# A change to a kernel

A Trainium2 kernel in raw Bass. Each change is traced through the code before it is run; then its result is given, and at the end why.

## The inputs

The reference program's inputs, by name, type and shape:

~~~text
L0_attn_x: float32 [8, 512, 256]
L0_attn_Wq: float32 [256, 256]
L0_attn_Wk: float32 [256, 256]
L0_attn_Wv: float32 [256, 256]
L0_attn_Wo: float32 [256, 256]
L0_attn_Wck: float32 [256, 16]
L0_attn_Wcv: float32 [256, 16]
L0_attn_Wg: float32 [16, 3]
L0_attn_bg: float32 [3]
L0_ffn_Wg: float32 [256, 1024]
L0_ffn_bg: float32 [1024]
L0_ffn_Wu: float32 [256, 1024]
L0_ffn_bu: float32 [1024]
L0_ffn_Wd: float32 [1024, 256]
L0_ffn_bd: float32 [256]
L0_ffn_Wq: float32 [256, 512]
L0_ffn_keys: float32 [4, 64, 2, 64]
L0_ffn_down_embed: float32 [1024, 256]
L0_ffn_up_embed: float32 [1024, 256]
~~~

## The kernel

This version passes the check below. Parts that the changes do not touch are left out, as marked.

~~~python
import concourse.bass as bass
from concourse import mybir
from contextlib import ExitStack
F32 = mybir.dt.float32
BF16 = mybir.dt.bfloat16
ALU = mybir.AluOpType
ACT = mybir.ActivationFunctionType
AX = mybir.AxisListType
B, T, C = 8, 512, 256
H, D, BLK = 16, 16, 16
NB = T // BLK
WIN = 32
P = 128
TT = T // P
HG = 4
# ... lines 16 to 27 left out
VW = D + 1
class Signal:
    def __init__(self, sem, per, ahead=False):
        self.sem, self.per, self.ahead = sem, per, ahead
    def at(self, turn, n=None):
        return turn.count(self.per, (self.per if n is None else n) + (self.per if self.ahead else 0))
    def before(self, turn, n=None):
# ... lines 35 to 38 left out
        self.pair, self.offset, self.half, self.index = pair, offset, offset % 2, pair * 2 + offset
# ... lines 40 to 44 left out
class Chain:
# ... lines 46 to 49 left out
    def link(self, ins):
        self.n += 1
        ins.then_inc(self.sem, 1)
        self.eng.wait_ge(self.sem, self.n if self.turn is None else self.turn.count(self.per, self.n))
    def end(self):
        assert self.n == self.per, f"{self.sem}: {self.n} links in a pass, {self.per} declared"
class Banks:
# ... lines 57 to 62 left out
        k, before = self.place(job)
# ... lines 64 to 67 left out
        if turn.step is turn and job in self.front:
# ... lines 69 to 72 left out
    def bank(self, job):
        return self.banks[self.place(job)[0]]
    def wait_free(self, eng, turn, job):
        eng.wait_ge(self.free[self.place(job)[0]], self._value(turn, job))
    def wait_full(self, eng, turn, job):
        eng.wait_ge(self.full[self.place(job)[0]], self._value(turn, job))
    def wait_read(self, eng, turn, job):
        eng.wait_ge(self.free[self.place(job)[0]], self._value(turn, job) + 1)
    def filled(self, job, ins):
        ins.then_inc(self.full[self.place(job)[0]], 1)
    def released(self, job, ins):
        ins.then_inc(self.free[self.place(job)[0]], 1)
# ... lines 85 to 89 left out
def build(nc, x, Wq, Wk, Wv, Wo, Wck, Wcv, Wg, bg, Fg, fbg, Fu, fbu, Fd, fbd, Rq, keys, down, up, out):
# ... lines 91 to 103 left out
    with outer:
        def make(stack):
            def sb(name, shape, dt=F32):
                return stack.enter_context(nc.sbuf_tensor(name, shape, dt))
# ... lines 108 to 112 left out
        sb, ps, sem = make(outer)
        ident = sb("ident", [P, P])
# ... lines 115 to 139 left out
        sb, _, _ = make(projecting)
# ... lines 141 to 148 left out
        with inner:
# ... lines 150 to 172 left out
            def _(sp):
# ... lines 174 to 190 left out
                for dst, src in ((wck, Wck), (wcv, Wcv)):
                    for h in range(8):
                        sp.dma_start(dst[16 * h:16 * h + 16, :, 16 * h:16 * h + 16],
                                     src.rearrange("(j d) e -> d j e", d=D)).then_inc(diag, 16)
# ... lines 195 to 329 left out
        with inner:
# ... lines 331 to 388 left out
            def _(sp):
# ... lines 390 to 405 left out
                def store_parts(n):
                    for a, dst in ((0, s_qs), (1, s_ks)):
                        sp.wait_ge(part_lo.sem, part_lo.at(n, a + 1))
# ... lines 409 to 413 left out
                def step(t, n, after):
                    i = t.index
                    if after:
                        sp.wait_ge(xn_ready.sem, xn_ready.at(t))
# ... lines 418 to 420 left out
                    sp.wait_ge(kc_ready.sem, kc_ready.at(t))
# ... lines 422 to 427 left out
                    sp.wait_ge(gate_ready.sem, gate_ready.at(t))
# ... lines 429 to 435 left out
            def _(pool):
# ... lines 437 to 442 left out
                g.memset(vo[:, :, :, D:VW], 1.0).then_inc(constants, 1)
                pool.sem_inc(armed, 1)
                with pool.Fori(0, B // 2) as w:
                    for half in range(2):
                        t = Turn(w, half)
                        for a in range(2):
                            pool.wait_ge(part_lo.sem, part_lo.before(t, a + 1))
                            pool.wait_ge(part_hi.sem, part_hi.at(t, a + 1))
                            g.tensor_tensor(rem[:, a, :, :], qk[:, half, a, :, :], parts[:, a, 0, :, :],
                                            ALU.subtract).then_inc(rem_hi.sem, 1)
                        for a in range(2):
                            pool.wait_ge(rem_hi.sem, rem_hi.at(t, a + 1))
                            pool.wait_ge(part_mid.sem, part_mid.at(t, a + 1))
# ... lines 456 to 458 left out
            def _(act):
# ... lines 460 to 462 left out
                def deviation(t):
                    act.wait_ge(var_ready.sem, var_ready.at(t))
                    s.activation(std[:, :], mv[:, :, 1], ACT.Sqrt, bias=eps[:, 0:1]).then_inc(std_ready.sem, 1)
                def split(n):
                    act.wait_ge(stored["qf"].sem, stored["qf"].before(n))
                    act.wait_ge(stored["parts"].sem, stored["parts"].before(n))
                    for a, name in ((0, "q"), (1, "k")):
# ... lines 470 to 476 left out
                        s.activation(parts[:, a, 0, :, :], qk[:, n.half, a, :, :], ACT.Copy).then_inc(part_hi.sem, 1)
                    for a in range(2):
                        act.wait_ge(rem_hi.sem, rem_hi.at(n, a + 1))
                        s.activation(parts[:, a, 1, :, :], rem[:, a, :, :], ACT.Copy).then_inc(part_mid.sem, 1)
                def low_parts(n):
                    for a in range(2):
                        act.wait_ge(rem_mid.sem, rem_mid.at(n, a + 1))
                        s.activation(parts[:, a, 2, :, :], rem[:, a, :, :], ACT.Copy).then_inc(part_lo.sem, 1)
# ... lines 485 to 489 left out
                def step(t, n, after):
# ... lines 491 to 497 left out
                    act.wait_ge(gate_in.sem, gate_in.at(t))
                    s.activation(gl[:, :, :], gl[:, :, :], ACT.Exp).then_inc(gate_exp.sem, 1)
# ... lines 500 to 503 left out
            def _(dve):
# ... lines 505 to 519 left out
                def normalize(t):
                    dve.wait_ge(std_ready.sem, std_ready.at(t))
                    cl.link(v.reciprocal(rstd[:, :], std[:, :]))
                    for i in range(TT):
                        v.tensor_scalar(xn[:, i, :], xin[:, t.half, i, :], mv[:, i, 0:1], rstd[:, i:i + 1],
                                        ALU.subtract, ALU.mult).then_inc(xn_ready.sem, 1)
                    cl.end()
# ... lines 527 to 531 left out
                def values(n):
                    dve.wait_ge(stored["v"].sem, stored["v"].before(n))
                    for j in range(2):
                        R.wait_full(dve, n, f"v{j}")
                        for i in range(2):
                            v.tensor_copy(vo[:, 2 * j + i, :, 0:D],
                                          R.bank(f"v{j}")[:, i * C:i * C + C].rearrange("p (h d) -> p h d", h=H))
                        last = v.tensor_copy(vn[:, 2 * j:2 * j + 2, :], R.bank(f"v{j}")[:, :].rearrange("p (i n) -> p i n", i=2))
                        R.released(f"v{j}", last)
# ... lines 541 to 551 left out
                def gates_in(t):
                    ch.start(t)
                    R.wait_full(dve, t, "gt")
                    dve.wait_ge(stored["gt"].sem, stored["gt"].before(t))
                    R.released("gt", v.tensor_tensor(
                        gl[:, :, :], R.bank("gt")[:, 0:16].rearrange("p (i n) -> p i n", i=TT)[:, :, 0:3],
                        bgb[:, None, :].broadcast_to([P, TT, 3]), ALU.add))
                    R.wait_read(dve, t, "gt")
# ... lines 560 to 570 left out
                def gates_out(t):
                    dve.wait_ge(gate_exp.sem, gate_exp.at(t))
# ... lines 573 to 575 left out
                    v.tensor_tensor(gl[:, :, 0], gl[:, :, 0], any_ok[:, :], ALU.mult).then_inc(gate_ready.sem, 1)
# ... lines 577 to 599 left out
            def _(pe):
                mm, tr = nc.tensor.matmul, nc.tensor.transpose
                pe.wait_ge(armed, 1)
                def transposed_tokens(n):
                    for c in range(2):
                        R.wait_free(pe, n, f"x{c}")
                        for i in range(TT):
                            if c == 0:
                                pe.wait_ge(xn_ready.sem, xn_ready.at(n, i + 1))
# ... lines 609 to 639 left out
                def values(n):
                    for j in range(2):
                        R.wait_free(pe, n, f"v{j}")
                        for i in range(2):
                            for c in range(2):
                                last = mm(R.bank(f"v{j}")[:, i * C:i * C + C],
                                          xT[:, n.half, c, (2 * j + i) * P:(2 * j + i + 1) * P],
                                          wv[:, c, :], start=(c == 0), stop=(c == 1))
                        R.filled(f"v{j}", last)
                def gates(t):
                    R.wait_free(pe, t, "gt")
# ... lines 651 to 680 left out
        with inner:
            sb, ps, sem = make(inner)
            SP3 = 96
            qo = sb("qo", [P, 2, HG, T], BF16)
            ko = sb("ko", [P, 2, HG, T], BF16)
            qf = sb("qf", [64, 2, T])
            kc = sb("kc", [64, 2, P])
            vc = sb("vc", [P, 2, HG * D])
            vv = sb("vv", [P, 2, TT, HG, VW])
            gt = sb("gt", [P, 2, TT, 3])
# ... lines 691 to 699 left out
            pcT = sb("pcT", [P, T])
            co = sb("co", [P, TT, HG * D])
            unsel = sb("unsel", [P, TT, HG, NB], BF16)
            bmax = sb("bmax", [P, TT, HG, NB])
            bsel = sb("bsel", [P, TT, HG, NB])
            smax = sb("smax", [P, TT * HG])
            smax_hi = sb("smax_hi", [P, TT * HG], BF16)
            lmax = sb("lmax", [P, HG * TT])
            shift_s = sb("shift_s", [P, TT, HG, NB], BF16)
# ... lines 709 to 720 stand in the diff
            hT = sb("hT", [P, FT, P])
            sim = sb("sim", [P, 2, PH, KEYS])
            t8 = sb("t8", [P, 2, PH, 8])
            marks = sb("marks", [P, 2, PH, KEYS])
            xy = sb("xy", [P, 2, PH, KEYS])
# ... lines 726 to 737 left out
            tw = sb("tw", [P, 2, 512])
            sw = sb("sw", [P, EX])
            cwT = sb("cwT", [P, EX // P, P])
            yo = sb("yo", [P, C])
            q_jobs = ["lc"] + [f"p{h}{k}" for h in range(HG) for k in (3, 0, 1)] + ["m0", "m1"]
# ... lines 743 to 756 stand in the diff
            late_in = [sem("late_in0"), sem("late_in1")]
            N_NEAR, N_PARTS, N_LATE = 3, 12, 4
            S = {}
            for name, per, ahead in (
# ... lines 761 to 767 stand in the diff
                    ("cw_done", 1, 0), ("tw_done", 2, 0), ("st_at", 16, 1), ("st_y", 16, 1)):
                S[name] = Signal(sem(name), per, ahead=bool(ahead))
            armed = sem("armed_u")
            carried = sem("carried")
            key_blocks = sem("key_blocks")
            near_chain, far_chain = sem("near_chain"), sem("far_chain")
            constants = sem("constants_u")
            def need(eng, name, t, n=None):
                eng.wait_ge(S[name].sem, S[name].at(t, n))
            def need_before(eng, name, t, n=None):
                eng.wait_ge(S[name].sem, S[name].before(t, n))
            def done(name, ins):
                ins.then_inc(S[name].sem, 1)
# ... lines 781 to 792 left out
            def _(sp):
                qs, ks = (a.rearrange("b r (g h d) t -> b g r d h t", g=G, d=D) for a in (s_qs, s_ks))
# ... lines 795 to 805 left out
                def load_parts(b, g, half):
                    q, k = row(qs, b)[g], row(ks, b)[g]
                    send([(to[D * n:D * n + D, half, :, :], src[r]) for to, src, parts in ((qo, q, (0, 0, 0, 1, 1, 2)), (ko, k, (0, 1, 2, 0, 1, 0)))
                          for n, r in enumerate(parts)], parts_in[half], N_PARTS)
                def load_late(b, g, half):
                    send([(vc[:, half, :], row(s_vc, b)[g]),
                          (vv[:, half, :, :, :].rearrange("p i h d -> p i (h d)"), row(vf, b)[g]),
                          (gt[:, half, :, :].rearrange("p i n -> p (i n)"), row(s_gt, b)),
# ... lines 814 to 819 left out
                def step(t, b_now, g_now, load_next=True):
                    half = t.half
                    b, g = (b_now, g_now + 2) if g_now < 2 else (b_now + 1, g_now - 2)
                    if load_next:
                        F.wait_full(sp, t, "u1")
# ... lines 825 to 831 stand in the diff
                    sp.dma_start(row(s_o, b_now)[:, :, HG * D * g_now:HG * D * (g_now + 1)].rearrange("i p n -> p i n"),
                                 at[:, :, :, :].rearrange("p i h d -> p i (h d)")).then_inc(S["st_at"].sem, 16)
                    Y.wait_read(sp, t, "y")
                    sp.dma_start(row(s_y.rearrange("(b g) p c -> b g p c", g=G), b_now)[g_now], yo[:, :]).then_inc(S["st_y"].sem, 16)
                def four(b, last=False):
# ... lines 837 to 842 left out
                for n in ("st_at", "st_y"):
                    sp.wait_ge(S[n].sem, 16 * (UNITS + 1))
            @block.gpsimd
            def _(pool):
                g_ = nc.gpsimd
# ... lines 848 to 854 stand in the diff
                               (shift_l[:, :, :, 2:NB], 0.0), (pto[:, :, :, :], 0.0), (pad[:, 0:4], 0.0)):
                    g_.memset(m, val).then_inc(constants, 1)
                pool.sem_inc(armed, 1)
                pool.wait_ge(constants, 6)
                pool.wait_ge(units_in, 16 * 5)
                def pad_wait():
                    g_.tensor_tensor(pad[:, 2:3], pad[:, 3:4], pad[:, 3:4], ALU.add)
                def compressed(t):
                    Q.wait_read(pool, t, "lc")
                    done("lc_done", g_.tensor_tensor(lc[:, :, :, 0:NB], lc[:, :, :, 0:NB],
                                                     block_no[:, :, None, :].broadcast_to([P, TT, HG, NB]), ALU.add))
                def shifts(t):
                    need(pool, "top_done", t)
                    pad_wait()
                    done("strike_done", g_.tensor_copy(strike[:, :, :, 0:4], top[:, :, :, 0:4]))
                    done("pc_in", g_.tensor_tensor(pc[:, :, :, :], lc[:, :, :, 0:NB],
                                                   top[:, :, :, 0:1].broadcast_to([P, TT, HG, NB]), ALU.subtract))
                    need(pool, "smax_done", t)
                    done("shift_lo", g_.tensor_tensor(
                        shift_s[:, :, :, 0:NB - 1], unsel[:, :, :, 0:NB - 1],
                        smax_hi[:, :].rearrange("p (i h) -> p i h", i=TT)[:, :, :, None].broadcast_to([P, TT, HG, NB - 1]),
                        ALU.add))
                    need(pool, "cfac_done", t)
                    done("pc_done", g_.tensor_tensor(pc[:, :, :, :], pc[:, :, :, :],
                                                     cfac[:, :, :, None].broadcast_to([P, TT, HG, NB]), ALU.mult))
                def candidates(t, behind=None):
                    need(pool, "xy_in", t)
                    done("xy_done", g_.tensor_tensor(xy[:, :, :, :], xy[:, :, :, :], sim[:, :, :, :], ALU.add))
                    done("cand_done", g_.tensor_tensor(cand[:, :, :, :], t8[:, 0, :, :, None].broadcast_to([P, PH, 8, 8]),
                                                       t8[:, 1, :, None, :].broadcast_to([P, PH, 8, 8]), ALU.add))
                    need(pool, "xy_done", t)
                    for h in range(PH):
                        done("sum_done", g_.tensor_tensor(sumxy[:, h, :, :], xy[:, 0, h, 0:XK, None].broadcast_to([P, XK, KEYS]),
                                                          xy[:, 1, h, None, :].broadcast_to([P, XK, KEYS]), ALU.add))
                        if h == 0:
                            need(pool, "c8_done", t)
                            done("e8_in", g_.tensor_tensor(e8[:, :, :], c8[:, :, :], c8[:, :, 0:1].broadcast_to([P, PH, 8]),
# ... lines 892 to 894 left out
                def weights(t):
                    for h in range(1, PH):
                        need(pool, "mw_done", t, h + 1)
                        if h > 1:
                            need(pool, "cw_sum", t, h - 1)
                        done("cw_sum", g_.tensor_tensor(cw[:, :], cw[:, :], mw[:, h % 2, :], ALU.add))
                def silu_weights(t):
                    need(pool, "clast_done", t)
                    F.wait_read(pool, t, "w0")
                    F.wait_read(pool, t, "w1")
                    done("cw_done", g_.tensor_tensor(cw[:, :], cw[:, :], sw[:, :], ALU.mult))
# ... lines 906 to 924 stand in the diff
                    need(pool, "sum_done", n)
                    g_.tensor_copy(ko[SP3:P, :, :, :].rearrange("p a h t -> p (a h) t"),
                                   onehot[SP3:P, None, :].broadcast_to([P - SP3, 2 * HG, T])).then_inc(key_blocks, 1)
                    pool.wait_ge(key_blocks, 1)
                    shifts(n)
                def step(t):
                    n = None if t.tail else t.next()
                    weights(t)
                    if n:
                        compressed(n)
                    if n:
                        candidates(n, behind=t)
# ... lines 937 to 946 stand in the diff
                s = nc.scalar
# ... lines 948 to 970 stand in the diff
                    if h >= 2:
                        need(act, "mw_done", t, h - 1)
                    done("ex_done", s.activation(ex[:, h % 2, :], sumxy[:, h, :, :].rearrange("p a b -> p (a b)"),
                                                 ACT.Exp, bias=nmax[:, h:h + 1]))
                def tanh(t, job, dst, name):
                    F.wait_full(act, t, job)
                    done(name, s.activation(dst, F.bank(job)[:, :], ACT.Tanh, scale=0.5))
                def key_scores(n):
                    F.wait_full(act, n, "sim")
                    F.released("sim", s.activation(sim[:, :, :, :].rearrange("p a h k -> p (a h k)"),
                                                   F.bank("sim")[:, :], ACT.Copy))
                def e8_exp(n):
                    need(act, "e8_in", n)
                    done("e8_exp", s.activation(e8[:, :, :], e8[:, :, :], ACT.Exp))
                def pc_exp(n):
                    need(act, "pc_in", n)
                    done("pc_exp", s.activation(pc[:, :, :, :], pc[:, :, :, :], ACT.Exp))
                def shifts(t):
                    K.wait_full(act, t, "aug")
                    K.released("aug", s.activation(shiftT[:, :], K.bank("aug")[:, :].bitcast(BF16)[:, 0:T], ACT.Copy))
                def head_shifts(t, h):
                    K.wait_full(act, t, f"a{h}")
                    K.released(f"a{h}", s.activation(qo[SP3:P, t.half, h, :], K.bank(f"a{h}")[SP3:P, :], ACT.Copy))
                def openings(t):
# ... lines 995 to 1001 stand in the diff
                    head_shifts(t, 0)
                    tanh(t, "g0", th[:, 0, :], "th_done")
                    need_before(act, "at_done", t)
                    K.wait_full(act, t, "co")
                    K.released("co", s.activation(co[:, :, :].rearrange("p i n -> p (i n)"),
                                                  K.bank("co")[:, 0:TT * HG * D], ACT.Copy))
# ... lines 1008 to 1012 left out
                def step(t):
# ... lines 1014 to 1025 left out
                    head(t, 2)
                    if n:
                        e8_exp(n)
                    head(t, 3)
                    for j in range(2):
# ... lines 1031 to 1036 stand in the diff
            @block.vector
            def _(dve):
                v = nc.vector
                dve.wait_ge(armed, 1)
                dve.wait_ge(constants, 6)
                cn = Chain(dve, near_chain, 10)
                cf = Chain(dve, far_chain, 10)
                def pad_wait():
                    v.memset(pad[:, 0:1], 0.0)
                def gate(t, j):
                    need(dve, "th_done", t, j + 1)
                    F.released(f"g{j}", v.scalar_tensor_tensor(gs[:, j, :], th[:, j, :], 1.0, F.bank(f"g{j}")[:, :],
                                                               ALU.add, ALU.mult))
                def up(t, j):
                    F.wait_read(dve, t, f"g{j}")
                    F.wait_full(dve, t, f"u{j}")
                    F.released(f"u{j}", v.tensor_tensor(hT[:, 4 * j:4 * j + 4, :].rearrange("p f t -> p (f t)"), gs[:, j, :],
                                                        F.bank(f"u{j}")[:, :], ALU.mult))
                def block_max(t, h, part):
                    job, tiles = ((f"p{h}3", ((3, 0),)), (f"p{h}0", ((0, 0), (2, P))), (f"p{h}1", ((1, 0),)))[part]
                    Q.wait_full(dve, t, job)
                    for i, o in tiles:
                        n = 8 * (i + 1)
                        last = v.tensor_reduce(bmax[:, i, h, 0:n],
                                               Q.bank(job)[:, o:o + n * BLK].rearrange("p (n j) -> p n j", j=BLK),
                                               AX.X, ALU.max)
                    Q.released(job, last)
                def compressed(t):
                    Q.wait_full(dve, t, "lc")
# ... lines 1066 to 1075 left out
                def local_max(t):
                    for j in range(2):
                        Q.wait_full(dve, t, f"m{j}")
# ... lines 1079 to 1105 left out
                def best_keys(t):
                    F.wait_read(dve, t, "sim")
# ... lines 1108 to 1118 left out
                    done("xy_in", v.tensor_scalar(xy[:, :, :, :], marks[:, :, :, :], TAKEN / 10, NEG, ALU.is_lt, ALU.mult))
                def best_pairs(t):
                    need(dve, "cand_done", t)
# ... lines 1122 to 1124 left out
                    done("c8_done", last)
                    need(dve, "c8_done", t)
                    done("nmax_done", v.tensor_scalar(nmax[:, :], c8[:, :, 0], -1.0, None, ALU.mult))
                def pair_sums(t):
                    need(dve, "e8_exp", t)
                    cn.link(v.tensor_reduce(esum[:, :], e8[:, :, :], AX.X, ALU.add))
                    cn.link(v.reciprocal(erec[:, :], esum[:, :]))
                def expert(t, h):
                    dst = cw[:, :] if h == 0 else mw[:, h % 2, :]
                    need(dve, "sum_done", t, h + 1)
                    if h == 3:
                        need(dve, "cw_sum", t, 1)
                    cf.link(v.tensor_scalar(dst, sumxy[:, h, :, :].rearrange("p a b -> p (a b)"), c8[:, h, 7:8],
                                            erec[:, h:h + 1], ALU.is_ge, ALU.mult))
                    need(dve, "ex_done", t, h + 1)
                    done("mw_done", v.tensor_tensor(dst, dst, ex[:, h % 2, :], ALU.mult))
                def last_expert(t):
                    need(dve, "cw_sum", t)
                    cf.link(v.tensor_reduce(csm[:, :], cw[:, :], AX.X, ALU.add))
                    cf.link(v.tensor_tensor(clast[:, :], cw[:, EX - 1:EX], csm[:, :], ALU.subtract))
                    done("clast_done", v.tensor_scalar(cw[:, EX - 1:EX], clast[:, :], float(PH), None, ALU.add))
                def expert_silu(t, j):
# ... lines 1147 to 1164 stand in the diff
                    need(dve, "xb_done", t)
                    Y.released("y", v.scalar_tensor_tensor(yo[:, :], Y.bank("y")[:, 0:C], 0.5, xb[:, t.half, :],
                                                           ALU.mult, ALU.add))
                def lead(n):
                    cn.start(n)
                    compressed(n)
                    for h in range(HG):
                        for part in range(3):
                            block_max(n, h, part)
# ... lines 1174 to 1180 left out
                def step(t):
                    n = None if t.tail else t.next()
                    cf.start(t)
# ... lines 1184 to 1192 left out
                    if n:
                        for part in range(3):
                            block_max(n, 0, part)
                    up(t, 0)
                    expert(t, 3)
                    if n:
                        for part in range(3):
                            block_max(n, 1, part)
                        best_keys(n)
                    gate(t, 1)
                    if n:
                        block_max(n, 2, 0)
                        block_max(n, 2, 1)
                    last_expert(t)
                    if n:
# ... lines 1208 to 1214 stand in the diff
                        pair_sums(n)
                        best_blocks(n)
                        local_max(n)
# ... lines 1218 to 1223 stand in the diff
            @block.tensor
            def _(pe):
                mm, tr = nc.tensor.matmul, nc.tensor.transpose
                pe.wait_ge(armed, 1)
                pe.wait_ge(units_in, 16 * 5)
                pe.wait_ge(constants, 6)
                def up_rows(t, name, j, k):
                    w_, kind = (wfg, 0) if name == "g" else (wfu, 1)
                    if k == 0:
                        F.wait_free(pe, t, f"{name}{j}")
                        mm(F.bank(f"{name}{j}")[:, :], bias3[:, kind, j, :], tile_of[:, :, :].rearrange("r k t -> r (k t)"),
                           start=True, stop=True)
                    o = P * (4 * j + k)
                    dst = F.bank(f"{name}{j}")[:, k * P:k * P + P]
                    for c in range(2):
                        last = mm(dst, w_[:, c, o:o + P], xt[:, t.half, c, :], start=False, stop=(c == 1),
                                  skip_group_check=True)
                    if k == 3:
                        F.filled(f"{name}{j}", last)
                def token_rows(t, job, w_, o):
                    F.wait_free(pe, t, job)
                    for c in range(2):
                        last = mm(F.bank(job)[:, :], xt[:, t.half, c, :], w_[:, c, o:o + 512], start=(c == 0), stop=(c == 1))
                    F.filled(job, last)
                def queries(t, h, part):
                    job, tiles = ((f"p{h}3", ((3, 0),)), (f"p{h}0", ((0, 0), (2, P))), (f"p{h}1", ((1, 0),)))[part]
                    Q.wait_free(pe, t, job)
# ... lines 1251 to 1258 left out
                def window(t, j):
                    job = f"m{j}"
                    Q.wait_free(pe, t, job)
# ... lines 1262 to 1264 left out
                    for h2 in range(2):
                        h = 2 * j + h2
                        for i in range(TT):
                            for q in range(4):
                                s0 = P * i + 32 * q
                                o = 64 * (TT * h2 + i)
                                k_ = (ko[0:SP3, t.half, h, s0 - 32:s0 + 32] if s0 else
                                      ko[0:SP3, t.half, h, 0:32][:, None, :].broadcast_to([SP3, 2, 32]))
                                last = mm(bank[32 * q:32 * q + 32, o:o + 64], qo[0:SP3, t.half, h, s0:s0 + 32], k_,
                                          start=False, stop=True, skip_group_check=True)
                    Q.filled(job, last)
                def keys_rows(t, h, part):
                    if part == 0:
                        K.wait_read(pe, t, f"a{h}")
                    if part < 3:
                        job = f"s{h}{part}"
                        K.wait_free(pe, t, job)
                        bank = K.bank(job)
                        for i, o in (((0, 0),), ((1, 0), (3, 384)), ((2, 0),))[part]:
                            n, m = T - P * i, (P if i < 3 else 112)
                            last = mm(bank[0:m, o:o + n], ko[:, t.half, h, P * i:P * i + m], qo[:, t.half, h, P * i:T],
                                      start=True, stop=True)
                            if i == 0:
                                last = mm(bank[:, 0:64], identb[:, :], causal_st[:, :], start=False, stop=True,
                                          skip_group_check=True)
                    else:
                        job = f"d{h}"
                        K.wait_free(pe, t, job)
                        bank = K.bank(job)
                        mm(bank[:, :], identb[:, :], window_st[:, None, :].broadcast_to([P, TT, P]), start=True, stop=False)
                        for i in range(TT):
                            mm(bank[:, P * i:P * i + P], ko[0:SP3, t.half, h, P * i:P * i + P],
# ... lines 1297 to 1331 stand in the diff
                    for i in range(TT):
                        last = mm(Q.bank("lc")[:, P * i:P * i + P], qf[:, t.half, P * i:P * i + P], kc[:, t.half, :],
                                  start=True, stop=True)
                    Q.filled("lc", last)
                def openings(t, part):
                    job = ("aug", "pcT", "off", "co")[part]
                    bank = K.bank(job)
                    if job == "aug":
                        need(pe, "shift_lo", t)
                        need(pe, "shift_done", t)
                        K.wait_free(pe, t, job)
                        for i in range(TT):
                            last = tr(bank[:, :].bitcast(BF16)[:, P * i:P * i + P],
                                      shift_l[:, i, :, :].rearrange("p h n -> p (h n)"), identb[:, :])
                    elif job == "pcT":
                        need(pe, "pc_done", t)
                        K.wait_free(pe, t, job)
                        for i in range(TT):
                            last = tr(bank[:, P * i:P * i + P], pc[:, i, :, :].rearrange("p h n -> p (h n)"), ident[:, :])
                    elif job == "off":
                        K.wait_free(pe, t, job)
                        mm(bank[96:128, 0:384], identb[:, 96:128], window_off[:, None, :].broadcast_to([P, 12, 32]),
                           start=True, stop=True)
                        for h in range(HG):
                            for i in range(TT - 1):
                                o = 32 * ((TT - 1) * h + i)
                                tq = slice(P * (i + 1), P * (i + 1) + 32)
                                mm(bank[96:128, o:o + 32], ko[0:SP3, t.half, h, P * i + 96:P * i + P], qo[0:SP3, t.half, h, tq],
                                   start=False, stop=False, skip_group_check=True)
                                last = mm(bank[96:128, o:o + 32], headones[:, h, 0:32], shiftT[:, tq], start=False,
                                          stop=True, skip_group_check=True)
                    else:
                        K.wait_free(pe, t, job)
                        loaded_by(pe, late_in, N_LATE, t)
                        for i in range(TT):
                            last = mm(bank[:, 64 * i:64 * i + 64], pcT[:, P * i:P * i + P], vc[:, t.half, :],
                                      start=True, stop=True)
                    K.filled(job, last)
                def head_shifts(t, h):
                    K.wait_free(pe, t, f"a{h}")
                    for i in range(TT):
                        last = mm(K.bank(f"a{h}")[SP3:P, P * i:P * i + P], shift_s[:, i, h, :], identb[:, :],
                                  start=True, stop=True)
                    K.filled(f"a{h}", last)
                def mlp_down(t, part):
                    if part == 0:
                        Y.wait_free(pe, t, "y")
                        F.wait_read(pe, t, "u1")
                    for f in (2 * part, 2 * part + 1):
                        mm(Y.bank("y")[:, 0:C], hT[:, f, :], wfd[:, f, :], start=(f == 0), stop=False)
                def transposed_weights(t):
                    need(pe, "cw_done", t)
                    for j in range(2):
                        F.wait_free(pe, t, f"t{j}")
# ... lines 1386 to 1389 left out
                def experts_down(t, j):
                    F.wait_read(pe, t, f"t{j}")
# ... lines 1392 to 1405 left out
                def step(t):
# ... lines 1407 to 1423 left out
                    for h in range(HG):
                        for part in range(4):
                            keys_rows(t, h, part)
                            if h < 3:
                                up_rows(t, "ugu"[h], (0, 1, 1)[h], part)
                            else:
                                mlp_down(t, part)
                            if n and part < 3:
# ... lines 1432 to 1450 stand in the diff
            sb, ps, sem = make(inner)
            wo = sb("wo", [P, 2, C])
            ar = sb("ar", [P, B, TT, C])
            yr = sb("yr", [P, B, TT, C])
            aT = sb("aT", [P, 2, 2, T])
            banks = [ps(f"fbank{i}", [P, 512]) for i in range(8)]
            R = Banks(banks, [sem(f"f_full{i}") for i in range(8)], [sem(f"f_free{i}") for i in range(8)],
                      ["a0", "a1", "o0", "o1"], front=["a0", "a1"])
# ... lines 1459 to 1461 left out
            done = sem("res_stored")
# ... lines 1463 to 1509 left out
            def _(act):
# ... lines 1511 to 1519 left out
                def step(t, n):
                    if n:
                        transposed(n)
                    R.wait_read(act, t, "o1")
                    act.dma_start(ov[t.index], yr[:, t.index, :, :]).then_inc(done, 16)
                steps(step, transposed)
                act.wait_ge(done, 16 * B)
            @block.vector
            def _(dve):
                dve.wait_ge(armed, 1)
                def step(t, n):
                    dve.wait_ge(y_in[t.index], 16)
                    for j in range(2):
                        R.wait_full(dve, t, f"o{j}")
                        part = yr[:, t.index, 2 * j:2 * j + 2, :]
# ... lines 1535 to 1555 left out
~~~

## The check

Each version is built for the chip and then run in the instruction-level simulator with its race detector on. The run must end, and the outputs must be finite and agree with the reference within bounds. A version can fail by a data race, a semaphore race, a deadlock, NaN or inf, wrong values, a read of memory that it has not written, or a refusal by the build. The simulator fills memory that was never written with NaN and refuses most reads of bytes that still belong to an earlier tile.

## Change 1, to the kernel above

~~~diff
--- before.py
+++ after.py
@@ -709,12 +709,13 @@
             shift_l = sb("shift_l", [P, TT, HG, NB], BF16)
             shiftT = sb("shiftT", [P, T], BF16)
             OFFS = [0, 512, 896, 1152]
-            pts = sb("pts", [P, 2, 1280])
-            ptl = sb("ptl", [P, 2, T])
+            pts = sb("pts", [P, HG, 1280])
+            ptl = sb("ptl", [P, HG, T])
             pto = sb("pto", [P, HG, TT - 1, 32])
-            rs = sb("rs", [P, 4 * TT])
-            fs = sb("fs", [P, 4 * TT])
-            on = sb("on", [P, 2, 4 * TT, D])
+            oT = sb("oT", [P, 2, T])
+            rs = sb("rs", [P, TT, HG])
+            fs = sb("fs", [P, TT, HG])
+            on = sb("on", [P, 2, TT, HG, D])
             at = sb("at", [P, TT, HG, D])
             th = sb("th", [P, 2, 512])
             gs = sb("gated", [P, 2, 512])
@@ -743,14 +744,14 @@
             k_jobs = ["aug", "pcT", "off", "a0", "co"]
             for h in range(HG):
                 k_jobs += [f"s{h}0", f"s{h}1", f"s{h}2"] + [f"a{h + 1}"] * (h < HG - 1) + [f"d{h}"]
+            k_jobs += ["vs", "vl", "ts", "tl"]
             def ring(name, n, jobs, front=()):
                 return Banks([ps(f"{name}_bank{i}", [P, 512]) for i in range(n)],
                              [sem(f"{name}_full{i}") for i in range(n)],
                              [sem(f"{name}_read{i}") for i in range(n)], jobs, front)
             Q = ring("q", 2, q_jobs, front=q_jobs)
-            K = ring("k", 2, k_jobs)
+            K = ring("k", 3, k_jobs)
             F = ring("f", 2, ["w0", "w1", "sim", "g0", "u0", "g1", "u1", "t0", "t1"], front=["sim"])
-            O = ring("o", 1, ["o0", "o1"])
             Y = ring("y", 1, ["y"])
             near_in = [sem("near_in0"), sem("near_in1")]
             parts_in = [sem("parts_in0"), sem("parts_in1")]
@@ -761,7 +762,7 @@
                     ("lc_done", 1, 0), ("top_done", 1, 0), ("strike_done", 1, 0),
                     ("pc_in", 1, 0), ("pc_exp", 1, 0), ("cfac_done", 1, 0), ("pc_done", 1, 0),
                     ("smax_done", 1, 0), ("shift_lo", 1, 0), ("shift_done", 1, 0),
-                    ("xb_done", 1, 0), ("pv", HG, 1), ("at_sum", 2, 0), ("at_done", 1, 1),
+                    ("xb_done", 1, 0), ("at_sum", 1, 0), ("at_done", 1, 1),
                     ("th_done", 2, 0), ("t8_done", 1, 0), ("xy_in", 1, 0), ("xy_done", 1, 0), ("cand_done", 1, 0),
                     ("c8_done", 1, 0), ("e8_in", 1, 0), ("e8_exp", 1, 0), ("nmax_done", 1, 0), ("sum_done", PH, 0),
                     ("ex_done", PH, 0), ("mw_done", PH, 0), ("cw_sum", PH - 1, 0), ("clast_done", 1, 0),
@@ -825,7 +826,7 @@
                         load_near(b, g, half)
                         K.wait_full(sp, t, "d3")
                         load_parts(b, g, half)
-                        O.wait_read(sp, t, "o1")
+                        K.wait_read(sp, t, "tl")
                         load_late(b, g, half)
                     need(sp, "at_done", t)
                     sp.sem_inc(carried, 1)
@@ -848,7 +849,7 @@
                 for s in S.values():
                     if s.ahead:
                         pool.sem_inc(s.sem, s.per)
-                for r in (Q, K, F, O, Y):
+                for r in (Q, K, F, Y):
                     for s in r.free:
                         pool.sem_inc(s, 1)
                 for m, val in ((lc[:, :, :, NB:NB + 4], LOWEST), (strike[:, :, :, 4:8], LOWEST), (bmax[:, :, :, :], 0.0),
@@ -906,19 +907,16 @@
                 def result_in(t):
                     loaded_by(pool, late_in, N_LATE, t)
                     done("xb_done", g_.tensor_tensor(xb[:, t.half, :], xb[:, t.half, :], bdb[:, :], ALU.add))
-                def branches(t, hp):
-                    if hp == 0:
-                        need_before(pool, "st_at", t)
-                    O.wait_read(pool, t, f"o{hp}")
-                    k0, k1 = (on[:, hp, 2 * TT * k:2 * TT * (k + 1), :].rearrange("p (h i) d -> p i h d", h=2)
-                              for k in range(2))
-                    done("at_sum", g_.tensor_tensor(at[:, :, 2 * hp:2 * hp + 2, :], k0, k1, ALU.add))
-                    if hp == 0:
-                        return
+                def branches(t):
+                    need_before(pool, "st_at", t)
+                    K.wait_read(pool, t, "co")
+                    K.wait_read(pool, t, "ts")
+                    merged = at[:, :, :, :].rearrange("p i h d -> p (i h) d")
+                    done("at_sum", g_.tensor_tensor(merged, on[:, 0, :, :, :].rearrange("p i h d -> p (i h) d"),
+                                                    co[:, :, :].rearrange("p i (h d) -> p (i h) d", h=HG), ALU.add))
                     need(pool, "at_sum", t)
-                    K.wait_read(pool, t, "co")
-                    done("at_done", g_.tensor_tensor(at[:, :, :, :].rearrange("p i h d -> p i (h d)"),
-                                                     at[:, :, :, :].rearrange("p i h d -> p i (h d)"), co[:, :, :], ALU.add))
+                    K.wait_read(pool, t, "tl")
+                    done("at_done", g_.tensor_tensor(merged, merged, on[:, 1, :, :, :].rearrange("p i h d -> p (i h) d"), ALU.add))
                 def lead(n):
                     compressed(n)
                     candidates(n)
@@ -937,10 +935,9 @@
                     else:
                         silu_weights(t)
                     result_in(t)
-                    branches(t, 0)
                     if n:
                         shifts(n)
-                    branches(t, 1)
+                    branches(t)
                 steps(pool, step, lead)
             @block.scalar
             def _(act):
@@ -948,23 +945,18 @@
                 act.wait_ge(armed, 1)
                 act.wait_ge(constants, 6)
                 def head(t, h):
-                    slot = h % 2
-                    if h < 2:
-                        need_before(act, "pv", t, h + 3)
-                    else:
-                        need(act, "pv", t, h - 1)
                     for j in range(3):
                         K.wait_full(act, t, f"s{h}{j}")
                         bank = K.bank(f"s{h}{j}")
                         n = T - j * P
-                        last = s.activation(pts[:, slot, OFFS[j]:OFFS[j] + n], bank[:, 0:n], ACT.Exp)
+                        last = s.activation(pts[:, h, OFFS[j]:OFFS[j] + n], bank[:, 0:n], ACT.Exp)
                         if j == 1:
-                            last = s.activation(pts[0:112, slot, OFFS[3]:OFFS[3] + P], bank[0:112, n:n + P], ACT.Exp)
+                            last = s.activation(pts[0:112, h, OFFS[3]:OFFS[3] + P], bank[0:112, n:n + P], ACT.Exp)
                         K.released(f"s{h}{j}", last)
                     if h < HG - 1:
                         head_shifts(t, h + 1)
                     K.wait_full(act, t, f"d{h}")
-                    K.released(f"d{h}", s.activation(ptl[:, slot, :], K.bank(f"d{h}")[:, :], ACT.Exp))
+                    K.released(f"d{h}", s.activation(ptl[:, h, :], K.bank(f"d{h}")[:, :], ACT.Exp))
                 def expert(t, h):
                     need(act, "nmax_done", t)
                     need(act, "sum_done", t, h + 1)
@@ -995,7 +987,6 @@
                     K.wait_full(act, t, "pcT")
                     K.released("pcT", s.activation(pcT[:, :], K.bank("pcT")[:, :], ACT.Copy))
                     expert(t, 2)
-                    need_before(act, "pv", t)
                     K.wait_full(act, t, "off")
                     K.released("off", s.activation(pto[96:128, :, :, :].rearrange("p h i c -> p (h i c)"),
                                                    K.bank("off")[96:128, 0:384], ACT.Exp))
@@ -1031,6 +1022,9 @@
                         F.wait_full(act, t, f"t{j}")
                         F.released(f"t{j}", s.activation(cwT[:, 4 * j:4 * j + 4, :].rearrange("p e t -> p (e t)"),
                                                          F.bank(f"t{j}")[:, :], ACT.Copy))
+                    for k, job in enumerate(("vs", "vl")):
+                        K.wait_full(act, t, job)
+                        K.released(job, s.activation(oT[:, k, :], K.bank(job)[:, :], ACT.Copy))
                     if n:
                         pc_exp(n)
                 steps(act, step, lead)
@@ -1147,18 +1141,19 @@
                     need(dve, "tw_done", t, j + 1)
                     F.released(f"w{j}", v.scalar_tensor_tensor(sw[:, 512 * j:512 * j + 512], tw[:, j, :], 1.0,
                                                                F.bank(f"w{j}")[:, :], ALU.add, ALU.mult))
-                def normalize(t, hp):
-                    need(dve, "pv", t, 2 * hp + 2)
-                    bank = O.bank(f"o{hp}")[:, 0:4 * TT * VW].rearrange("p (n d) -> p n d", d=VW)
-                    cf.link(v.reciprocal(rs[:, :], bank[:, :, D]))
-                    cf.link(v.tensor_tensor(fs[:, :].rearrange("p (k h i) -> p k h i", k=2, h=2),
-                                            rs[:, :].rearrange("p (k h i) -> p k h i", k=2, h=2),
-                                            gt[:, t.half, :, 1:3].rearrange("p i k -> p k i")[:, :, None, :]
-                                            .broadcast_to([P, 2, 2, TT]), ALU.mult))
-                    if hp == 0:
+                def normalize(t, k):
+                    job = ("ts", "tl")[k]
+                    K.wait_full(dve, t, job)
+                    bank = K.bank(job)[:, :].rearrange("p (i h w) -> p i h w", i=TT, h=HG)
+                    cf.link(v.reciprocal(rs[:, :, :], bank[:, :, :, D]))
+                    cf.link(v.tensor_tensor(fs[:, :, :], rs[:, :, :],
+                                            gt[:, t.half, :, 1 + k:2 + k].broadcast_to([P, TT, HG]), ALU.mult))
+                    if k == 0:
                         need_before(dve, "at_done", t)
-                    O.released(f"o{hp}", v.tensor_tensor(on[:, hp, :, :], bank[:, :, 0:D],
-                                                         fs[:, :, None].broadcast_to([P, 4 * TT, D]), ALU.mult))
+                    K.released(job, v.tensor_tensor(on[:, k, :, :, :].rearrange("p i h d -> p (i h) d"),
+                                           K.bank(job)[:, :].rearrange("p (n w) -> p n w", w=32)[:, :, 0:D],
+                                           fs[:, :, :].rearrange("p i h -> p (i h)")[:, :, None].broadcast_to([P, TT * HG, D]),
+                                           ALU.mult))
                 def result(t):
                     Y.wait_full(dve, t, "y")
                     need_before(dve, "st_y", t)
@@ -1208,7 +1203,6 @@
                         block_max(n, 2, 2)
                         best_pairs(n)
                     up(t, 1)
-                    normalize(t, 0)
                     if n:
                         for part in range(3):
                             block_max(n, 3, part)
@@ -1218,6 +1212,7 @@
                         shifts(n)
                         cn.end()
                     result(t)
+                    normalize(t, 0)
                     normalize(t, 1)
                     cf.end()
                 steps(dve, step, lead)
@@ -1297,35 +1292,37 @@
                                qo[0:SP3, t.half, h, P * i:P * i + P], start=False, stop=False)
                         last = mm(bank[:, :], headones[:, h, :], shiftT[:, :], start=False, stop=True)
                     K.filled(job, last)
-                def values(t, h, part):
-                    hp, h2 = divmod(h, 2)
-                    slot = h % 2
-                    bank = O.bank(f"o{hp}")
-                    if part == 0:
-                        if h2 == 0:
-                            O.wait_free(pe, t, f"o{hp}")
-                        for j in (1, 2):
-                            K.wait_read(pe, t, f"s{h}{j}")
-                    if part < 3:
-                        for i in ((0, 1), (2,), (3,))[part]:
-                            o = VW * (TT * h2 + i)
-                            for j in range(i + 1):
-                                m = P if j < 3 else 112
-                                c = OFFS[j] + P * (i - j)
-                                mm(bank[:, o:o + VW], pts[0:m, slot, c:c + P], vv[0:m, t.half, j, h, :],
-                                   start=(j == 0), stop=(j == i))
-                        return
-                    K.wait_read(pe, t, f"d{h}")
-                    if h == 0:
-                        K.wait_read(pe, t, "off")
+                def selected_values(t):
+                    K.wait_free(pe, t, "vs")
+                    K.wait_read(pe, t, "s32")
+                    bank = K.bank("vs")
+                    for j in range(TT):
+                        m = P if j < 3 else 112
+                        for h in range(HG):
+                            last = mm(bank[32 * h:32 * h + VW, P * j:T], vv[0:m, t.half, j, h, :],
+                                      pts[0:m, h, OFFS[j]:OFFS[j] + T - P * j], start=(j == 0), stop=(j == TT - 1),
+                                      skip_group_check=True)
+                    K.filled("vs", last)
+                def local_values(t):
+                    K.wait_free(pe, t, "vl")
+                    K.wait_read(pe, t, "d3")
+                    bank = K.bank("vl")
                     for i in range(TT):
-                        o = VW * (2 * TT + TT * h2 + i)
-                        last = mm(bank[:, o:o + VW], ptl[:, slot, P * i:P * i + P], vv[:, t.half, i, h, :],
-                                  start=True, stop=True)
-                        if i:
-                            last = mm(bank[0:32, o:o + VW], pto[:, h, i - 1, :], vv[:, t.half, i - 1, h, :],
-                                      start=False, stop=True, skip_group_check=True)
-                    done("pv", last)
+                        for h in range(HG):
+                            last = mm(bank[32 * h:32 * h + VW, P * i:P * i + P], vv[:, t.half, i, h, :],
+                                      ptl[:, h, P * i:P * i + P], start=(i == 0), stop=False, skip_group_check=True)
+                    for i in range(1, TT):
+                        for h in range(HG):
+                            last = mm(bank[32 * h:32 * h + VW, P * i:P * i + 32], vv[:, t.half, i - 1, h, :],
+                                      pto[:, h, i - 1, :], start=False, stop=(i == TT - 1), skip_group_check=True)
+                    K.filled("vl", last)
+                def token_values(t, k):
+                    K.wait_read(pe, t, ("vs", "vl")[k])
+                    job = ("ts", "tl")[k]
+                    K.wait_free(pe, t, job)
+                    for i in range(TT):
+                        last = tr(K.bank(job)[:, P * i:P * i + P], oT[:, k, P * i:P * i + P], ident[:, :])
+                    K.filled(job, last)
                 def compressed(t):
                     Q.wait_free(pe, t, "lc")
                     loaded_by(pe, near_in, N_NEAR, t)
@@ -1432,19 +1429,17 @@
                                 queries(n, h, part)
                             if part == 2 and h < HG - 1:
                                 head_shifts(t, h + 1)
-                            if h > 0:
-                                values(t, h - 1, part)
                     transposed_weights(t)
+                    selected_values(t)
                     if n:
                         window(n, 0)
-                    values(t, 3, 0)
+                    local_values(t)
                     experts_down(t, 0)
-                    values(t, 3, 1)
+                    token_values(t, 0)
                     if n:
                         window(n, 1)
-                    values(t, 3, 2)
                     experts_down(t, 1)
-                    values(t, 3, 3)
+                    token_values(t, 1)
                 steps(pe, step, lead)
         inner = ExitStack()
         with inner:
~~~

### Trace

1. Hunks in order.
- Buffers: `pts` and `ptl` go from 2 slots to HG=4. `oT` [P,2,T] is new. `rs`/`fs` become [P,TT,HG] and `on` becomes [P,2,TT,HG,D].
- Rings: `k_jobs` gains `vs, vl, ts, tl`, K goes from 2 to 3 banks, O is removed.
- Signals: `pv` is gone and `at_sum` has per 1.
- SP: `load_late` waits for the read of `tl`.
- Pool: the O arming is dropped. One `branches(t)` adds `on[:,0]`+`co`, then `on[:,1]`, after `shifts(n)`.
- ACT: the `pv` waits are removed, slots are indexed by h, and `vs`/`vl` are copied into `oT`.
- DVE: `normalize(t,k)` reads `ts`/`tl`, and both calls follow `result`.
- PE: `values` becomes `selected_values`, `local_values` and `token_values`.

2. PSUM space. Before: Q2+K2+F2+O1+Y1=8 banks. After: 2+3+2+1=8. All eight 2 KiB banks are used and none is exceeded.

3. SBUF growth per partition: `pts` +2·1280·4=10240, `ptl` +2·512·4=4096, `oT` 4096, the rest 0. That is 18432 B. Too many declarations are left out to form the total, so this stays an open build risk.

4. Ring placement. `k_jobs` was 5+5+5+5+4=24 and is now 28. Does 28 over 3 banks break `place`? Its body is left out. F already runs 9 jobs and Q 15 jobs on 2 banks, so a job count that the banks do not divide is in use. With index mod 3, bank 0 holds aug, a0, s01, d0, s12, s20, a3, s31, vs, tl. Bank 1 holds pcT, co, ..., d2, s32, vl. Bank 2 holds off, s00, ..., d3, ts. PE issue order (s0, s1, s2, a, d per head, then vs, vl, ts, tl) follows the list.

5. Unwritten rows. `selected_values` writes `bank[32 * h:32 * h + VW, ...]`, 17 rows per quadrant, but ACT copies `K.bank(job)[:, :]`, all 128. Are rows 17..31 of a quadrant NaN in unit 0? Bank 0: d0 wrote [128,512] in full, and later scores overwrote it, s20 again in full. Bank 1: d2 wrote [128,512] before s32 and vl. Both are finite. The transpose moves stale rows to columns 32h+17..31, which `[:, :, :, D]` (column 16) and `[:, :, 0:D]` never read.

6. Written bits for `vs`. For each h, j=0 has `start=True` over columns 0:512 in quadrant h. j=1 adds at 128:512, j=2 at 256:512, j=3 with m=112 at 384:512. The Trainium skill's PSUM page confines the clear to one bank and the quadrants written, so head 1's start leaves head 0's bits alone. Offsets: j=3 reads 1152:1280, the end of `pts`. Rows 112:128 there are never read.

7. Written bits for `vl`. i=0 starts on columns 0:128 and clears the quadrant's whole bank. i=1..3 find clear bits and overwrite. Then `pto` adds at P·i:P·i+32, where the bits are set. Only the last calls carry `stop=True`; that flag has no hardware effect, and `skip_group_check=True` is present. `pto` rows 0:96 were zeroed by the memset counted in `constants`.

8. Operand legality. lhsT `vv` [m,17] fp32, rhs fp32, at most 512 columns, output starting at 0/32/64/96, each within one column tile. Window and `off` already write at such starts. `tr` uses fp32 `ident` into an fp32 bank. The Pool operands `at`, `on`, `co` are all SBUF. DVE has one PSUM input in the multiply.

9. Layout. `ts` column P·i+32h+w is token tile i, head h, value w. `(i h w)` and `(n w)` with w=32 match. `fs` takes gate 1+k, where 0 was selected and 1 local before. `co` viewed `(i h) d` has strides 64 and 16, which merge.

10. Removed `pv` waits.
- `pts[h]`, turn t+1: ACT waits for `s{h}0` full, which PE fills after `selected_values(t)`. The skill's TensorE page says MATMULs start and end in program order, so the earlier read is over.
- `ptl`: behind `d{h}` in the same way.
- `pto`: behind `off` of t+1, after `local_values(t)`.
- `oT`: written after `vs`/`vl` full of t+1, beyond `token_values(t)`.

11. Reads after writes. `selected_values` waits for the read of `s32`. ACT is strict FIFO, so earlier heads' exps are complete. `local_values` waits for `d3`, which is later than the read of `off`. `token_values` waits for `vs` or `vl` read. All closed.

12. SP reload. `load_late` overwrites `vv`, `vc`, `gt` and possibly `xb` (the end of the list is not printed). The `tl` release is the last DVE op, after `result(t)`'s `xb` read and after both gate reads. PE read `vv` before filling `ts`.

13. Chain count: expert 4 + last_expert 2 + normalize 2·2 = 10, equal to the declared 10. `on` is guarded by `need_before(dve, "at_done", t)` at k=0, ahead of both writes. `fs` for k=1 is rewritten after the k=0 multiply on the same FIFO engine, behind the linked reciprocal.

14. `at`/`co`. `need_before(pool, "st_at", t)` precedes the first write, and `need(pool, "at_sum", t)` orders the in-place add. ACT overwrites `co` only after the previous `at_done`, which follows `at_sum`.

15. Deadlock, middle unit. PE: t0/t1, vs, window(n,0), vl, experts 0, ts, window(n,1), experts 1, tl. ACT: t0, t1, vs, vl, then `pc_exp(n)`. window(n,0) needs DVE's `block_max(n,3)`, which now has no `normalize` ahead of it. `local_max(n)` needs window(n,1), behind ts, which needs only ACT's vs read. Pool `shifts(n)` needs `smax_done` and `cfac_done`; DVE `shifts(n)` presumably needs `pc_exp`, which ACT reaches after vl. Then result and normalize run, then `branches(t)`. Could `tl` stall on its bank? Its predecessor there is vs, read by ACT already. The next `aug` waits for DVE's `tl` read, which depends on nothing that PE issues from that `aug` on. No cycle. In the tail, n is absent and the same chain is shorter.

16. Semaphore race. The bank 0 and bank 2 free counters are raised by both ACT and DVE. In bank 2, d3 read → PE `wait_free` ts → DVE release → PE `wait_free` off. Each increment is behind the previous one.

17. Weighing. No fault appears in the printed lines. The riskiest access is ACT's full-bank copy of `vs`/`vl`, closed by the full-width `mm(bank[:, :], ...)` of d0 and d2. What remains is SBUF space and the hidden body of `place`. The forecast is that it passes.

Verdict before the run: it passes the check (chance of passing: 80 in 100).

### Result

The version failed with a data race.

~~~text
RaceCondition: Single-core race (core 0)
READ(shiftT) without proper synchronization with prior op WRITE(shiftT) which is Activation instruction #120, but this READ is only synchronized with Activation instructions through #118.
Prior Instruction I-2282 : ACT Activation wait:S[k_full0]>=R[Activation_tmp_2279] out=[dt.bfloat16@shiftT_set:[[512, 128], [1, 512]]] in=[dt.bfloat16@k_bank0_set:[[1024, 128], [1, 512]], 0, 1, 0] func=ActivationFunctionType.Copy  update:S[k_read0]++1
Current Instruction I-3859 :  PE Matmult out=[dt.float32@k_bank2_set+49152:[[512, 32], [1, 32]]] in=[dt.bfloat16@shiftT_set+128:[[512, 128], [1, 32]], dt.bfloat16@headones_set:[[512, 128], [1, 32]]] start_tensor_calc=False stop_tensor_calc=True tile_size=(128, 32) tile_position=(0, 96) 
~~~

## Trying a fix

The message names PE reading `shiftT` columns 128 to 159 for `k_bank2`, rows 96 on: the first `headones` matmul of `off`. The unsynchronised write is Activation #120, the `aug` copy from `k_bank0`; PE is synchronised with Activation only through #118. `off` is index 2 of `k_jobs`. With two banks it followed `aug` in bank 0, so `K.wait_free(pe, t, job)` also waited for ACT's read of `aug`, whose copy writes `shiftT`. `K = ring("k", 3, k_jobs)` moves it to bank 2, where that wait covers no job of this unit. A repair can restore that wait. The `off` branch needs it; `co` now follows `pcT` in bank 1, and `d0` comes after `a0`, whose own `wait_free` covers `aug`, so neither has the slip.

~~~diff
--- before.py
+++ after.py
@@ -1348,4 +1348,5 @@
                     elif job == "off":
                         K.wait_free(pe, t, job)
+                        K.wait_read(pe, t, "aug")
                         mm(bank[96:128, 0:384], identb[:, 96:128], window_off[:, None, :].broadcast_to([P, 12, 32]),
                            start=True, stop=True)
~~~

The new wait puts ACT's copy into `shiftT` ahead of every `off` matmul. ACT's copy itself waits only for the `aug` fill, which PE has already issued, and nothing ahead of it on ACT waits for this `off`, so no cycle arises; the next increment of that counter is `a0`, issued behind this wait. No space or link count changes. The failure came in an early opening, so later faults could still be hidden, above all among orderings that once rode on `pv` in left-out lines. The printed ones check out. Chance of passing: 82 in 100.

The patched version passed the check.

The check found no second fault behind the race; the patched version was not run on a chip. The patch cures the fault: the added `K.wait_read(pe, t, "aug")` gives back the order that the third bank removed, and adds none beyond it. It gives up only an overlap of `off` with the copy it depends on. The third bank and the rest of the change stay, and no other printed place needs mending.

## Why change 1 failed

A free wait waits only on its own bank's counter: it covers the last read of that bank and whatever is ordered before that read, and nothing else. The rule comes from the code of `wait_free`. Before the change, the shared bank's free wait protected the `off` matmuls; no other printed wait before them covers the copy. A chip would be exposed too (not run): the Trainium skill's architecture page says that engines run in parallel, synchronize only through semaphores, and that unsynced access to the same memory is a real hazard. PE could read an earlier unit's `shiftT`.

The trace in hindsight. The trace's forecast was wrong. Step 4 computed the new placement correctly, "bank 0 holds aug" and "Bank 2 holds off", but used it there only to check that 28 jobs fit 3 banks and that PE's issue order follows the list. The ordering that the old two-bank placement gave to other buffers was never listed.

Step 16 came closest: it traced "PE `wait_free` off" back to DVE's `ts` release, which shows that this wait no longer touches `aug`. It checked only the counter, not what the `off` matmuls read. Step 10 examined `pto` and step 11 the reads of `pts`, `ptl`, `pto` and `oT`; `shiftT` appears in no step.

The printed `off` branch settles it: its only wait is `K.wait_free(pe, t, job)`, and it then reads `shiftT[:, tq]`. Step 17's "No fault appears in the printed lines" is therefore false.

To carry over. When a ring of PSUM banks changes its bank count, list for each `wait_free` the old and the new predecessor on that bank, and check every SBUF buffer that the old predecessor's reader wrote, in that instruction or earlier, and that the waiting job or a later one on its engine reads: some other wait must still order the two.
